# Batched embedding lookup, weighted pairwise interactions and a three-layer top network

A Trainium2 kernel in raw Bass, and a series of changes to it. Each change is traced through the code, then its result is given.

The batch runs as 8 tiles of 256 rows; Pool gathers two fields per phase into `stage`, PE transposes them, and ACT and DVE split each embedding into a rounded part and a remainder in `moving`. Each tile has 64 items: PE forms products with `k_halves` in `t_ps`, DVE multiplies them by `e_t` into `prod`, and PE sums items two at a time into one of two `z_ps` banks, which ACT copies to `z_sb`. Before and during the first tile the kernel matrix is also loaded by SP in 16 loads, rounded by ACT and completed by DVE or Pool in 31 pieces. The MLP of a tile runs in seven steps during items 1 to 7 of the next tile; the last tile's runs after its items. Every engine follows its own program, and counting semaphores such as `moving_ready`, `half_multiplied`, `items_summed` and `z_stored` order the engines.

## The inputs

The reference program's inputs, by name, type and shape:

~~~text
dense_ctx: float32 [2048, 16]
ids: int32 [2048, 32]
tbl_0: float32 [1250, 64]
tbl_1: float32 [1250, 64]
tbl_2: float32 [1000, 64]
tbl_3: float32 [12500, 64]
tbl_4: float32 [125000, 64]
tbl_5: float32 [1250, 64]
tbl_6: float32 [1000, 64]
tbl_7: float32 [1250, 64]
tbl_8: float32 [1250, 64]
tbl_9: float32 [125000, 64]
tbl_10: float32 [1000, 64]
tbl_11: float32 [12500, 64]
tbl_12: float32 [1000, 64]
tbl_13: float32 [1000, 64]
tbl_14: float32 [125000, 64]
tbl_15: float32 [1000, 64]
tbl_16: float32 [1000, 64]
tbl_17: float32 [12500, 64]
tbl_18: float32 [1250, 64]
tbl_19: float32 [1000, 64]
tbl_20: float32 [12500, 64]
tbl_21: float32 [1000, 64]
tbl_22: float32 [1250, 64]
tbl_23: float32 [1000, 64]
tbl_24: float32 [1000, 64]
tbl_25: float32 [1000, 64]
tbl_26: float32 [1250, 64]
tbl_27: float32 [1250, 64]
tbl_28: float32 [12500, 64]
tbl_29: float32 [12500, 64]
tbl_30: float32 [1000, 64]
tbl_31: float32 [1000, 64]
W_top1: float32 [512, 512]
b_top1: float32 [512]
W_top2: float32 [512, 256]
b_top2: float32 [256]
W_top3: float32 [256, 1]
L0_rec_kernel: float32 [64, 496, 64]
~~~

## The kernel

This version passes the check below.

~~~python
from contextlib import ExitStack
import numpy as np
import concourse.bass as bass
from concourse import mybir
F32 = mybir.dt.float32
F32R = mybir.dt.float32r
I32 = mybir.dt.int32
U32 = mybir.dt.uint32
ALU = mybir.AluOpType
ACT = mybir.ActivationFunctionType
BATCH, FIELDS, DIM, DENSE = 2048, 32, 64, 16
H1, H2 = 512, 256
PAIRS = FIELDS * (FIELDS - 1) // 2
PHASES = FIELDS // 2
N = 256
SUBS = N // 128
TILES = BATCH // N
K_COLS = PAIRS * DIM
PIECE = 1024
PIECES = K_COLS // PIECE
K_LOADS = (PIECES + 1) // 2
Z_BLOCKS = (PAIRS + DENSE) // 128
H1_BLOCKS, H2_BLOCKS = H1 // 128, H2 // 128
MLP_STEPS = H1_BLOCKS + H2_BLOCKS + 1
MLP_AT = {n + 1: n for n in range(MLP_STEPS)}
STAGE_SLOTS = 8
MOVING_SLOTS = 4
T_SLOTS = 2
PROD_SLOTS = 4
SUM_LAG = 3
K_SLOTS = 5
def plan():
    k_order, at = [], {}
    for m in range(PHASES):
        at[(2 * m, 2 * m + 1)] = len(k_order) * DIM
        k_order.append((2 * m, 2 * m + 1))
        for k in ([m - 1] if m % 2 else []) + list(range(m - m % 2)):
            for c in (2 * m, 2 * m + 1):
                for r in (2 * k, 2 * k + 1):
                    at[(r, c)] = len(k_order) * DIM
                    k_order.append((r, c))
    items = []
    for m in range(PHASES):
        if m % 2:
            chunks = [(at[(2 * m - 2, c)], 2 * DIM, c) for c in (2 * m, 2 * m + 1)]
            chunks += [(at[(2 * n, 2 * n + 1)], DIM, 2 * n + 1) for n in (m - 1, m)]
            items.append({"m": m, "k": m - 1, "tail": m // 2, "chunks": chunks})
        for k in range(0, m - 1, 2):
            chunks = [(at[(2 * kk, c)], 2 * DIM, c) for kk in (k, k + 1) for c in (2 * m, 2 * m + 1)]
            items.append({"m": m, "k": k, "tail": None, "chunks": chunks})
    def pair_row(r, c):
        return r * (FIELDS - 1) - r * (r - 1) // 2 + c - r - 1
    z_rows = [None] * (PAIRS + DENSE)
    per_bank = 2 * len(items) // Z_BLOCKS
    for i, item in enumerate(items):
        bank, s = divmod(i, per_bank)
        for q, (_, columns, c) in enumerate(item["chunks"]):
            row = 128 * (2 * bank + s % 2) + 32 * q + 2 * (s // 2)
            if columns == DIM:
                z_rows[row] = pair_row(c - 1, c)
                z_rows[row + 1] = PAIRS + 2 * item["tail"] + q - 2
            else:
                k = item["k"] + (q // 2 if item["tail"] is None else 0)
                z_rows[row] = pair_row(2 * k, c)
                z_rows[row + 1] = pair_row(2 * k + 1, c)
    assert sorted(z_rows) == list(range(PAIRS + DENSE))
    return [pair_row(r, c) for r, c in k_order], items, z_rows
HALVES = (slice(0, 64), slice(64, 128))
K_ORDER, ITEM_LIST, Z_ROWS = plan()
ITEMS = len(ITEM_LIST)
Z_BANKS = Z_BLOCKS // 2
ITEMS_PER_BANK = ITEMS // Z_BANKS
FIRST_ITEM = [next(i for i, x in enumerate(ITEM_LIST) if x["m"] >= m) for m in range(PHASES)]
LAST_ITEM = [max(i for i, x in enumerate(ITEM_LIST) if m in {c // 2 for _, _, c in x["chunks"]})
             for m in range(PHASES)]
LAST_USE = [max(i for i, x in enumerate(ITEM_LIST) if k in (x["k"], x["k"] + 1))
            for k in range(PHASES)]
TAIL_ITEM = [i for i, x in enumerate(ITEM_LIST) if x["tail"] is not None]
EARLY = 4
PREPARE = {i: [] for i in range(ITEMS + 1)}
for _p in range(EARLY, PHASES):
    PREPARE[max(LAST_ITEM[_p - MOVING_SLOTS] + 1, FIRST_ITEM[_p] - 6, _p - 3)].append((0, _p))
for _p in range(EARLY - 1):
    PREPARE[FIRST_ITEM[PHASES - 1] + 2 + 2 * _p].append((1, _p))
PREPARE[ITEMS].append((1, EARLY - 1))
FIRST_EARLY = 2
PREPARE_FIRST = {i: [] for i in range(ITEMS + 1)}
for _p in range(FIRST_EARLY, PHASES):
    PREPARE_FIRST[max(LAST_ITEM[_p - MOVING_SLOTS] + 1 if _p >= MOVING_SLOTS else 0,
                      FIRST_ITEM[_p] - min(6, _p // 2))].append((0, _p))
for _i in PREPARE:
    PREPARE_FIRST[_i] += [x for x in PREPARE[_i] if x[0]]
def last_piece(i):
    return max(col + width - 1 for col, width, _ in ITEM_LIST[i]["chunks"]) // PIECE
K_LEAD = 14
K_AHEAD = 3
K_EARLY = {-2: 5, -1: 3, 0: 1, FIRST_ITEM[2]: 2, FIRST_ITEM[3]: 2, FIRST_ITEM[4]: 1,
           FIRST_ITEM[5]: 1, FIRST_ITEM[6]: 1, FIRST_ITEM[7]: 1}
K_LOWER_AT = {i: [] for i in range(-2, ITEMS)}
_place = [i for i, n in K_EARLY.items() for _ in range(n)]
for _piece in range(len(_place), PIECES):
    _first = next(i for i in range(ITEMS) if last_piece(i) >= _piece)
    _place.append(max(_place[-1], _first - K_LEAD))
K_UPPER_AT = {i: [] for i in range(-2, ITEMS)}
for _piece in range(PIECES):
    K_LOWER_AT[_place[_piece]].append(_piece)
    K_UPPER_AT[_place[max(0, _piece - K_AHEAD)]].append(_piece)
K_POOL_AT = {7 + n: [piece] for n, piece in enumerate(range(12, PIECES - 3, 2))}
K_POOL_AT[PHASES - 1] = [PIECES - 3, PIECES - 1]
POOL_PIECES = [piece for pieces in K_POOL_AT.values() for piece in pieces]
assert not any(piece % 2 for piece in POOL_PIECES)
def pool_prepares(last):
    return sum(piece <= last for piece in POOL_PIECES)
def wait_count(engine, semaphore, count):
    if isinstance(count, int) and count <= 0:
        return
    engine.wait_ge(semaphore, count)
def dlrm_tower(nc, ids, tables, kernel, w1, b1, w2, b2, w3, dense, sel_in, ident_in, y_out):
    ctx = ExitStack()
    with ctx:
        def sb(name, shape, dt=F32):
            return ctx.enter_context(nc.sbuf_tensor(name, shape, dt))
        def sem(name):
            return ctx.enter_context(nc.semaphore(name))
        def prod_slot(i):
            return prod[:, i // 2 % (PROD_SLOTS // 2), :, i % 2, :]
        k_halves = sb("k_halves", [128, K_COLS], F32R)
        stage = sb("stage", [128, STAGE_SLOTS, SUBS, 2 * DIM])
        e_t = sb("e_t", [128, PHASES, N])
        moving = sb("moving", [128, MOVING_SLOTS, 2, 2, N], F32R)
        prod = sb("prod", [128, PROD_SLOTS // 2, 4, 2, N])
        k_raw = sb("k_raw", [128, K_SLOTS - 1, PIECE])
        w1_sb = k_raw[:, 0:2, :].rearrange("p a (b n) -> p (a b) n", n=H1)
        w2_sb = k_raw[:, 2].rearrange("p (b n) -> p b n", n=H2)
        z_sb = sb("z_sb", [128, Z_BLOCKS, N])
        h1_sb = sb("h1_sb", [128, H1_BLOCKS, N])
        k_slot = [k_raw[:, s, :] for s in range(K_SLOTS - 1)] + [h1_sb[:].rearrange("p b n -> p (b n)")]
        y_sb = h1_sb[0:1, 0, :]
        h2_sb = sb("h2_sb", [128, H2_BLOCKS, N])
        w3_sb = sb("w3_sb", [128, H2_BLOCKS])
        b1_sb = sb("b1_sb", [128, H1_BLOCKS])
        b2_sb = sb("b2_sb", [128, H2_BLOCKS])
        sel = sb("sel", [128, 94])
        ident = sb("ident", [128, 128])
        idx = sb("idx", [128, 2, 32], I32)
        t_ps = ctx.enter_context(nc.psum_tensor("t_ps", [128, T_SLOTS, 4, N], F32))
        z_ps = ctx.enter_context(nc.psum_tensor("z_ps", [128, Z_BANKS, 2, N], F32))
        e_ps = ctx.enter_context(nc.psum_tensor("e_ps", [128, 512], F32))
        mlp_ps = ctx.enter_context(nc.psum_tensor("mlp_ps", [128, 512], F32))
        ident_loaded = sem("ident_loaded")
        sel_loaded = sem("sel_loaded")
        mlp_weights_loaded = sem("mlp_weights_loaded")
        k_loaded = [sem(f"k_loaded{s}") for s in range(K_SLOTS)]
        k_rounded = sem("k_rounded")
        k_prepared = sem("k_prepared")
        k_prepared_pool = sem("k_prepared_pool")
        idx_loaded = [sem(f"idx_loaded{h}") for h in range(2)]
        first_idx_loaded = sem("first_idx_loaded")
        gathered = [sem(f"gathered{s}") for s in range(STAGE_SLOTS)]
        transposed = sem("transposed")
        upper_ready = sem("upper_ready")
        lower_ready = sem("lower_ready")
        moving_ready = sem("moving_ready")
        dense_loaded = [sem(f"dense_loaded{s}") for s in range(2)]
        half_formed = sem("half_formed")
        half_multiplied = sem("half_multiplied")
        items_summed = sem("items_summed")
        z_stored = sem("z_stored")
        mlp_formed = sem("mlp_formed")
        mlp_stored = sem("mlp_stored")
        y_written = sem("y_written")
        slots_granted = sem("slots_granted")
        def all_tiles(engine, tile):
            tile(0, True, False)
            with engine.Fori(1, TILES - 1) as t:
                tile(t, False, False)
            tile(TILES - 1, False, True)
        def wait_for_k(engine, piece):
            engine.wait_ge(k_prepared, piece + 1 - pool_prepares(piece))
            wait_count(engine, k_prepared_pool, pool_prepares(piece))
        def k_lower(tensor_tensor, prepared, piece):
            here, there = HALVES[piece % 2], HALVES[1 - piece % 2]
            cols = slice(piece * PIECE, (piece + 1) * PIECE)
            tensor_tensor(k_halves[there, cols], k_slot[piece // 2 % K_SLOTS][here],
                          k_halves[here, cols], ALU.subtract).then_inc(prepared, 1)
        block = ctx.enter_context(nc.Block())
        @block.gpsimd
        def _(pool):
            half_pairs = PHASES // 2
            def load_idx(t, half):
                for s in range(STAGE_SLOTS):
                    wait_count(pool, gathered[s], (t * 2 + half - 1) * 64)
                pool.dma_start(idx[:, half, :], ids[t, half]).then_inc(idx_loaded[half], 16)
            def tile(t, first, last):
                for p in range(PHASES):
                    half = p // half_pairs
                    if p % half_pairs == 0:
                        if first and half == 0:
                            pool.wait_ge(first_idx_loaded, 16)
                        else:
                            pool.wait_ge(idx_loaded[half], (t + half) * 16)
                    wait_count(pool, transposed, t * PHASES + p - STAGE_SLOTS + 1)
                    pool.sem_inc(slots_granted, 1)
                    for field in range(2):
                        for sub in range(SUBS):
                            column = (p % half_pairs) * 4 + 2 * field + sub
                            pool.indirect_dma_start(
                                stage[:, p % STAGE_SLOTS, sub, field * DIM:(field + 1) * DIM], None,
                                tables[2 * p + field],
                                bass.IndirectOffsetOnAxis(
                                    ap=idx[:, half, column:column + 1].bitcast(U32), axis=0),
                            ).then_inc(gathered[p % STAGE_SLOTS], 16)
                    if p == half_pairs - 1:
                        load_idx(t, 1)
                    if first:
                        for piece in K_POOL_AT.get(p, []):
                            pool.wait_ge(k_rounded, piece + 1)
                            k_lower(nc.gpsimd.tensor_tensor, k_prepared_pool, piece)
                    if p == PHASES - 1 and not last:
                        load_idx(t + 1, 0)
            all_tiles(pool, tile)
        @block.sync
        def _(sp):
            def load_k(load):
                if load >= K_SLOTS:
                    wait_for_k(sp, 2 * (load - K_SLOTS) + 1)
                partitions = 128 if 2 * load + 1 < PIECES else 64
                sp.dma_start(k_slot[load % K_SLOTS][0:partitions], kernel[load, 0:partitions]
                             ).then_inc(k_loaded[load % K_SLOTS], 16)
            def after_piece(piece):
                if piece % 2 and piece // 2 + K_SLOTS < K_LOADS:
                    load_k(piece // 2 + K_SLOTS)
                if piece == PIECES - 1:
                    wait_for_k(sp, piece)
                    for to, source in ((w1_sb, w1), (w2_sb, w2), (w3_sb[:], w3), (b1_sb[:], b1),
                                       (b2_sb[:], b2)):
                        sp.dma_start(to, source).then_inc(mlp_weights_loaded, 16)
            def load_dense(t, tail):
                i = TAIL_ITEM[tail]
                wait_count(sp, items_summed, t * ITEMS + i - PROD_SLOTS + 1)
                sp.dma_start(prod_slot(i)[DIM:DIM + 1, 2:4, :], dense[t, tail]
                             ).then_inc(dense_loaded[tail % 2], 16)
            def tile(t, first, last):
                for i in range(ITEMS):
                    if first:
                        for piece in K_LOWER_AT[i]:
                            after_piece(piece)
                    if i + 1 in TAIL_ITEM:
                        load_dense(t, TAIL_ITEM.index(i + 1))
                if not last:
                    load_dense(t + 1, 0)
            sp.dma_start(ident[:], ident_in).then_inc(ident_loaded, 16)
            load_k(0)
            load_k(1)
            sp.dma_start(sel[:], sel_in).then_inc(sel_loaded, 16)
            for load in range(2, K_SLOTS):
                load_k(load)
            load_dense(0, 0)
            for piece in K_LOWER_AT[-2] + K_LOWER_AT[-1]:
                after_piece(piece)
            all_tiles(sp, tile)
        @block.tensor
        def _(pe):
            def transpose_pair(t, p):
                g = t * PHASES + p
                uses = 2 * t + p // STAGE_SLOTS + 1
                pe.wait_ge(gathered[p % STAGE_SLOTS], uses * 64)
                wait_count(pe, upper_ready, g)
                for sub in range(SUBS):
                    last = nc.tensor.transpose(e_ps[:, sub * 128:(sub + 1) * 128],
                                               stage[:, p % STAGE_SLOTS, sub, :], ident[:])
                last.then_inc(transposed, 1)
            def form(t, i, first):
                item = ITEM_LIST[i]
                if first:
                    wait_for_k(pe, last_piece(i))
                pe.wait_ge(moving_ready, t * PHASES + item["m"] + 1)
                for q, (col, width, c) in enumerate(item["chunks"]):
                    if q % 2 == 0:
                        wait_count(pe, half_multiplied, 2 * (t * ITEMS + i - T_SLOTS) + q // 2 + 1)
                    for half in range(2):
                        last = nc.tensor.matmul(
                            t_ps[0:width, i % T_SLOTS, q, :], k_halves[:, col:col + width],
                            moving[:, (c // 2) % MOVING_SLOTS, c % 2, half, :],
                            start=(half == 0), stop=(half == 1))
                    if q % 2:
                        last.then_inc(half_formed, 1)
            def sum_two(t, i):
                bank, s = divmod(i, ITEMS_PER_BANK)
                selector = slice(30 - s, 62 - s)
                start, stop = s == 0, s == ITEMS_PER_BANK - 2
                two = prod[:, i // 2 % (PROD_SLOTS // 2)]
                pe.wait_ge(half_multiplied, 2 * (t * ITEMS + i + 2))
                tails = [ITEM_LIST[i + j]["tail"] for j in range(2)]
                for tail in tails:
                    if tail is not None:
                        pe.wait_ge(dense_loaded[tail % 2],
                                   (t * (len(TAIL_ITEM) // 2) + tail // 2 + 1) * 16)
                if start:
                    wait_count(pe, z_stored, (t - 1) * Z_BANKS + bank + 1)
                for q in range(4):
                    if q < 2 or tails == [None, None]:
                        last = nc.tensor.matmul(z_ps[32 * q:32 * q + 32, bank], sel[:, selector],
                                                two[:, q], start=start, stop=stop)
                        continue
                    out = z_ps[32 * q:32 * q + 32, bank]
                    if start:
                        nc.tensor.matmul(out.rearrange("p j (a n) -> p (j a) n", n=128), sel[:, 62:94],
                                         ident[:].unsqueeze(1).to_broadcast([128, 2 * SUBS, 128]),
                                         start=True, stop=False)
                    for j, tail in enumerate(tails):
                        rows = 128 if tail is None else DIM + 1
                        last = nc.tensor.matmul(out[:, j, :], sel[0:rows, selector],
                                                two[0:rows, q, j, :], start=False,
                                                stop=stop and j == 1)
                last.then_inc(items_summed, 2)
            def mlp_step(t, n, final=False):
                if n == 0:
                    pe.wait_ge(mlp_weights_loaded, 5 * 16)
                    pe.wait_ge(z_stored, (t + 1) * Z_BANKS)
                elif final:
                    stored = n if n in (H1_BLOCKS, MLP_STEPS - 1) else n - 1
                    wait_count(pe, mlp_stored, t * MLP_STEPS + stored)
                else:
                    pe.wait_ge(mlp_stored, t * MLP_STEPS + n)
                ps = e_ps if final and n % 2 else mlp_ps
                if n < H1_BLOCKS:
                    out, source, blocks = ps[:, 0:N], z_sb, Z_BLOCKS
                    weights = w1_sb[:, :, n * 128:(n + 1) * 128]
                elif n < MLP_STEPS - 1:
                    j = n - H1_BLOCKS
                    out, source, blocks = ps[:, 0:N], h1_sb, H1_BLOCKS
                    weights = w2_sb[:, :, j * 128:(j + 1) * 128]
                else:
                    out, source, blocks = ps[0:1, 0:N], h2_sb, H2_BLOCKS
                    weights = w3_sb[:].unsqueeze(2)
                for b in range(blocks):
                    last = nc.tensor.matmul(out, weights[:, b, :], source[:, b, :], start=(b == 0),
                                            stop=(b == blocks - 1))
                last.then_inc(mlp_formed, 1)
            def tile(t, first, last):
                for i in range(ITEMS + 1):
                    for ahead, p in (PREPARE_FIRST if first else PREPARE)[i]:
                        if not (last and ahead):
                            transpose_pair(t + ahead, p)
                    if i < ITEMS:
                        form(t, i, first)
                        if i == 0 and not first:
                            sum_two(t - 1, ITEMS - 2)
                        elif i % 2 and i > 1:
                            sum_two(t, i - SUM_LAG)
                        if i in MLP_AT and not first:
                            mlp_step(t - 1, MLP_AT[i])
            pe.wait_ge(ident_loaded, 16)
            for p in range(FIRST_EARLY):
                transpose_pair(0, p)
            pe.wait_ge(sel_loaded, 16)
            all_tiles(pe, tile)
            sum_two(TILES - 1, ITEMS - 2)
            pe.wait_ge(upper_ready, TILES * PHASES)
            for n in range(MLP_STEPS):
                mlp_step(TILES - 1, n, final=True)
        @block.vector
        def _(dve):
            def prepare_k(i):
                for piece in K_LOWER_AT[i]:
                    if piece not in POOL_PIECES:
                        dve.wait_ge(k_rounded, piece + 1)
                        k_lower(nc.vector.tensor_tensor, k_prepared, piece)
            def e_lower(t, p):
                dve.wait_ge(upper_ready, t * PHASES + p + 1)
                for field, here in enumerate(HALVES):
                    done = nc.vector.tensor_tensor(
                        moving[here, p % MOVING_SLOTS, field, 1, :], e_t[here, p, :],
                        moving[here, p % MOVING_SLOTS, field, 0, :], ALU.subtract)
                done.then_inc(lower_ready, 1)
            def multiply(t, i):
                item = ITEM_LIST[i]
                k, slot, target = item["k"], i % T_SLOTS, prod_slot(i)
                wait_count(dve, items_summed, t * ITEMS + i - PROD_SLOTS + 1)
                for h in range(2):
                    dve.wait_ge(half_formed, 2 * (t * ITEMS + i) + h + 1)
                    if h == 0 or item["tail"] is None:
                        nc.vector.tensor_tensor(
                            target[:, 2 * h:2 * h + 2, :], t_ps[:, slot, 2 * h:2 * h + 2, :],
                            e_t[:, k + h:k + h + 1, :].to_broadcast([128, 2, N]), ALU.mult
                        ).then_inc(half_multiplied, 1)
                    else:
                        nc.vector.tensor_tensor(
                            target[0:DIM, 2:4, :], t_ps[0:DIM, slot, 2:4, :], e_t[0:DIM, k:k + 2, :],
                            ALU.mult).then_inc(half_multiplied, 1)
            def prepare(t, i, first, last):
                for ahead, p in (PREPARE_FIRST if first else PREPARE)[i]:
                    if not (last and ahead):
                        e_lower(t + ahead, p)
            def tile(t, first, last):
                for i in range(ITEMS):
                    if first:
                        prepare(t, i, first, last)
                        prepare_k(i)
                    multiply(t, i)
                    if not first:
                        prepare(t, i, first, last)
                prepare(t, ITEMS, first, last)
            for p in range(FIRST_EARLY):
                prepare_k(p - FIRST_EARLY)
                e_lower(0, p)
            all_tiles(dve, tile)
        @block.scalar
        def _(act):
            def k_upper(piece):
                load = piece // 2
                act.wait_ge(k_loaded[load % K_SLOTS], (load // K_SLOTS + 1) * 16)
                here = HALVES[piece % 2]
                nc.scalar.copy(k_halves[here, piece * PIECE:(piece + 1) * PIECE],
                               k_slot[load % K_SLOTS][here]).then_inc(k_rounded, 1)
            def e_upper(t, p):
                act.wait_ge(transposed, t * PHASES + p + 1)
                if not isinstance(t, int) or t > 0:
                    act.wait_ge(half_multiplied, 2 * ((t - 1) * ITEMS + LAST_USE[p] + 1))
                nc.scalar.copy(e_t[:, p, :], e_ps[:, 0:N])
                before = t if p >= MOVING_SLOTS else t - 1
                wait_count(act, half_formed, 2 * (before * ITEMS + LAST_ITEM[p - MOVING_SLOTS] + 1))
                for field, here in enumerate(HALVES):
                    done = nc.scalar.copy(moving[here, p % MOVING_SLOTS, field, 0, :],
                                          e_ps[here, 0:N])
                done.then_inc(upper_ready, 1)
            def e_across(t, p):
                act.wait_ge(lower_ready, t * PHASES + p + 1)
                for field, here in enumerate(HALVES):
                    done = nc.scalar.copy(moving[HALVES[1 - field], p % MOVING_SLOTS, field],
                                          moving[here, p % MOVING_SLOTS, field])
                done.then_inc(moving_ready, 1)
            def store_z(t, bank):
                act.wait_ge(items_summed, t * ITEMS + (bank + 1) * ITEMS_PER_BANK)
                nc.scalar.copy(z_sb[:, 2 * bank:2 * bank + 2, :], z_ps[:, bank]).then_inc(z_stored, 1)
            def mlp_step(t, n, final=False):
                act.wait_ge(mlp_formed, t * MLP_STEPS + n + 1)
                ps = e_ps if final and n % 2 else mlp_ps
                if n < H1_BLOCKS:
                    nc.scalar.activation(h1_sb[:, n, :], ps[:, 0:N], ACT.Relu,
                                         bias=b1_sb[:, n:n + 1]).then_inc(mlp_stored, 1)
                elif n < MLP_STEPS - 1:
                    j = n - H1_BLOCKS
                    nc.scalar.activation(h2_sb[:, j, :], ps[:, 0:N], ACT.Relu,
                                         bias=b2_sb[:, j:j + 1]).then_inc(mlp_stored, 1)
                else:
                    nc.scalar.copy(y_sb, ps[0:1, 0:N]).then_inc(mlp_stored, 1)
                    act.wait_ge(mlp_stored, (t + 1) * MLP_STEPS)
                    act.dma_start(y_out[t], y_sb).then_inc(y_written, 16)
            def tile(t, first, last):
                for i in range(ITEMS + 1):
                    for ahead, p in (PREPARE_FIRST if first else PREPARE)[i]:
                        if not (last and ahead):
                            e_upper(t + ahead, p)
                            e_across(t + ahead, p)
                    if first and i < ITEMS:
                        for piece in K_UPPER_AT[i]:
                            k_upper(piece)
                    bank, s = divmod(i - SUM_LAG + 1, ITEMS_PER_BANK)
                    if s == 0 and bank > 0:
                        store_z(t, bank - 1)
                    if i == 0 and not first:
                        store_z(t - 1, Z_BANKS - 1)
                    if i in MLP_AT and not first:
                        mlp_step(t - 1, MLP_AT[i])
                if not first:
                    act.wait_ge(y_written, t * 16)
            act.dma_start(idx[:, 0, :], ids[0, 0]).then_inc(first_idx_loaded, 16)
            for p in range(FIRST_EARLY):
                for piece in K_UPPER_AT[p - FIRST_EARLY]:
                    k_upper(piece)
                e_upper(0, p)
                e_across(0, p)
            all_tiles(act, tile)
            store_z(TILES - 1, Z_BANKS - 1)
            for n in range(MLP_STEPS):
                mlp_step(TILES - 1, n, final=True)
            act.wait_ge(y_written, TILES * 16)
def kernel(**inputs):
    import concourse.bacc as bacc
    from concourse.bass_utils import run_bass_kernel_spmd
    nc = bacc.Bacc("TRN2", target_bir_lowering=False, num_devices=1)
    arrays = {}
    def give(name, array):
        array = np.ascontiguousarray(array)
        arrays[name] = array
        return nc.dram_tensor(name, array.shape, mybir.dt.from_np(array.dtype),
                              kind="ExternalInput").ap()
    ids = np.asarray(inputs["ids"]).reshape(TILES, SUBS, 128, 2, PHASES // 2, 2)
    ids = give("ids_in", ids.transpose(0, 3, 2, 4, 5, 1).reshape(TILES, 2, 128, 32))
    tables = [give(f"table_{f}", inputs[f"tbl_{f}"]) for f in range(FIELDS)]
    k = np.asarray(inputs["L0_rec_kernel"])[:, K_ORDER, :].reshape(DIM, PIECES, PIECE)
    k = np.concatenate([k, k[:, :2 * K_LOADS - PIECES]], axis=1).transpose(1, 0, 2)
    k = give("kernel_in", k.reshape(K_LOADS, 2 * DIM, PIECE))
    w1 = give("w1_in", np.asarray(inputs["W_top1"])[Z_ROWS].reshape(Z_BLOCKS, 128, H1).transpose(1, 0, 2))
    b1 = give("b1_in", np.asarray(inputs["b_top1"]).reshape(H1_BLOCKS, 128).T)
    w2 = give("w2_in", np.asarray(inputs["W_top2"]).reshape(H1_BLOCKS, 128, H2).transpose(1, 0, 2))
    b2 = give("b2_in", np.asarray(inputs["b_top2"]).reshape(H2_BLOCKS, 128).T)
    w3 = give("w3_in", np.asarray(inputs["W_top3"]).reshape(H2_BLOCKS, 128).T)
    dense = np.asarray(inputs["dense_ctx"]).reshape(TILES, N, DENSE // 2, 2)
    dense = give("dense_in", dense.transpose(0, 2, 3, 1).reshape(TILES, DENSE // 2, 1, 2, N))
    sel = np.zeros((128, 94), np.float32)
    sel[0:64, 30] = 1.0
    sel[64:128, 31] = 1.0
    sel = give("sel_in", sel)
    ident = give("ident_in", np.eye(128, dtype=np.float32))
    y = nc.dram_tensor("y_out", (TILES, 1, N), F32, kind="ExternalOutput").ap()
    dlrm_tower(nc, ids, tables, k, w1, b1, w2, b2, w3, dense, sel, ident, y)
    result = run_bass_kernel_spmd(nc, [arrays], core_ids=[0])
    return result.results[0]["y_out"].reshape(BATCH, 1)
~~~

## The check

Each version is built for the chip and then run in the instruction-level simulator with its race detector on. The run must end, and the outputs must be finite and agree with the reference within bounds. A version can fail by a data race (a PSUM bank conflict among them), a semaphore race, a deadlock, NaN or inf, wrong values, a read of memory that it has not written, or a refusal by the build. The simulator fills memory that was never written with NaN and refuses most reads of bytes that still belong to an earlier tile.

## Change 1, to the kernel above

~~~diff
--- before.py
+++ after.py
@@ -79,7 +79,7 @@
 EARLY = 4
 PREPARE = {i: [] for i in range(ITEMS + 1)}
 for _p in range(EARLY, PHASES):
-    PREPARE[max(LAST_ITEM[_p - MOVING_SLOTS] + 1, FIRST_ITEM[_p] - 6, _p - 3)].append((0, _p))
+    PREPARE[max(LAST_ITEM[_p - MOVING_SLOTS] + 1, FIRST_ITEM[_p] - 6, 2 * _p - 7)].append((0, _p))
 for _p in range(EARLY - 1):
     PREPARE[FIRST_ITEM[PHASES - 1] + 2 + 2 * _p].append((1, _p))
 PREPARE[ITEMS].append((1, EARLY - 1))
@@ -87,7 +87,7 @@
 PREPARE_FIRST = {i: [] for i in range(ITEMS + 1)}
 for _p in range(FIRST_EARLY, PHASES):
     PREPARE_FIRST[max(LAST_ITEM[_p - MOVING_SLOTS] + 1 if _p >= MOVING_SLOTS else 0,
-                      FIRST_ITEM[_p] - min(6, _p // 2))].append((0, _p))
+                      FIRST_ITEM[_p] - min(6, (_p + 1) // 2))].append((0, _p))
 for _i in PREPARE:
     PREPARE_FIRST[_i] += [x for x in PREPARE[_i] if x[0]]
 def last_piece(i):
@@ -449,21 +449,29 @@
                     act.wait_ge(mlp_stored, (t + 1) * MLP_STEPS)
                     act.dma_start(y_out[t], y_sb).then_inc(y_written, 16)
             def tile(t, first, last):
+                waiting = []
                 for i in range(ITEMS + 1):
-                    for ahead, p in (PREPARE_FIRST if first else PREPARE)[i]:
-                        if not (last and ahead):
-                            e_upper(t + ahead, p)
-                            e_across(t + ahead, p)
+                    now = [(t + ahead, p) for ahead, p in (PREPARE_FIRST if first else PREPARE)[i]
+                           if not (last and ahead)]
+                    for which in now:
+                        e_upper(*which)
+                        if first and i < ITEMS:
+                            e_across(*which)
+                    bank, s = divmod(i - SUM_LAG + 1, ITEMS_PER_BANK)
+                    if s == 0 and bank > 0:
+                        store_z(t, bank - 1)
+                    if i == ITEMS and not last:
+                        store_z(t, Z_BANKS - 1)
+                    for which in waiting:
+                        e_across(*which)
+                    waiting = [] if first and i < ITEMS else now
                     if first and i < ITEMS:
                         for piece in K_UPPER_AT[i]:
                             k_upper(piece)
-                    bank, s = divmod(i - SUM_LAG + 1, ITEMS_PER_BANK)
-                    if s == 0 and bank > 0:
-                        store_z(t, bank - 1)
-                    if i == 0 and not first:
-                        store_z(t - 1, Z_BANKS - 1)
                     if i in MLP_AT and not first:
                         mlp_step(t - 1, MLP_AT[i])
+                for which in waiting:
+                    e_across(*which)
                 if not first:
                     act.wait_ge(y_written, t * 16)
             act.dma_start(idx[:, 0, :], ids[0, 0]).then_inc(first_idx_loaded, 16)
~~~

ACT holds most `e_across` calls back by one item, stores a tile's last z bank at `i == ITEMS` instead of in the next tile, and two preparation schedules shift. Two things are to be checked: whether each deferred `e_across` raises `moving_ready` before ACT blocks on work needing it, and whether `sum_two(t, ITEMS - 2)` can complete without anything ACT issues after `store_z(t, Z_BANKS - 1)`.

After tile 0, `PREPARE` places phases 4 to 15 at items 1, 3, 5, 7, 10, 14, 19, 24, 30, 36, 43 and 50, and the next tile's phases 0 to 3 at 58, 60, 62 and 64. Slots are two or more apart, so each `e_across` at the following item, or at the tile's end for phase 3, precedes the next `e_upper`. Phase 4 is raised at item 2 and used from item 4, phase 5 at 4 and used from 6, phase 15 at 51 and used from 56. `e_upper` of phase 8 at item 10 waits for item 6 to be formed, which needs phase 5. Tile 0 below item 64 still calls `e_across` at once. The first place holds.

`store_z(t, 1)` waits for `items_summed` at `64t + 64`. PE reaches `sum_two(t, 62)` after `form(t + 1, 0)`, which needs next-tile phases 0 and 1, raised by item 61. Its `half_multiplied` count comes from `multiply(t, 63)`, which DVE issues before phase 3's `e_lower`. PE's phase 3 transpose needs Pool's gathers and, from ACT, phase 2's `e_upper`, issued at 62. The `e_across` behind `store_z` serves item 2 onward, so no circle forms.

Verdict: it passes the check.

Result: the version passed the check.

## Change 2, to the kernel above

~~~diff
--- before.py
+++ after.py
@@ -140,7 +140,7 @@
         w3_sb = sb("w3_sb", [128, H2_BLOCKS])
         b1_sb = sb("b1_sb", [128, H1_BLOCKS])
         b2_sb = sb("b2_sb", [128, H2_BLOCKS])
-        sel = sb("sel", [128, 94])
+        sel = sb("sel", [128, 62])
         ident = sb("ident", [128, 128])
         idx = sb("idx", [128, 2, 32], I32)
         t_ps = ctx.enter_context(nc.psum_tensor("t_ps", [128, T_SLOTS, 4, N], F32))
@@ -305,14 +305,12 @@
                         continue
                     out = z_ps[32 * q:32 * q + 32, bank]
                     if start:
-                        nc.tensor.matmul(out.rearrange("p j (a n) -> p (j a) n", n=128), sel[:, 62:94],
-                                         ident[:].unsqueeze(1).to_broadcast([128, 2 * SUBS, 128]),
-                                         start=True, stop=False)
+                        nc.tensor.matmul(out, sel[0:DIM, selector], two[0:DIM, q], start=True,
+                                         stop=False)
                     for j, tail in enumerate(tails):
-                        rows = 128 if tail is None else DIM + 1
-                        last = nc.tensor.matmul(out[:, j, :], sel[0:rows, selector],
-                                                two[0:rows, q, j, :], start=False,
-                                                stop=stop and j == 1)
+                        rows = slice(DIM if start else 0, 128 if tail is None else DIM + 1)
+                        last = nc.tensor.matmul(out[:, j, :], sel[rows, selector], two[rows, q, j, :],
+                                                start=False, stop=stop and j == 1)
                 last.then_inc(items_summed, 2)
             def mlp_step(t, n, final=False):
                 if n == 0:
@@ -500,7 +498,7 @@
     w3 = give("w3_in", np.asarray(inputs["W_top3"]).reshape(H2_BLOCKS, 128).T)
     dense = np.asarray(inputs["dense_ctx"]).reshape(TILES, N, DENSE // 2, 2)
     dense = give("dense_in", dense.transpose(0, 2, 3, 1).reshape(TILES, DENSE // 2, 1, 2, N))
-    sel = np.zeros((128, 94), np.float32)
+    sel = np.zeros((128, 62), np.float32)
     sel[0:64, 30] = 1.0
     sel[64:128, 31] = 1.0
     sel = give("sel_in", sel)
~~~

In `sum_two`, the zero-writing matmul that opens a bank with a tail item becomes a matmul over rows `0:DIM`, the following matmuls start at row `DIM`, and `sel` narrows. Two things are to be checked: whether matmuls on different row ranges write the same `z_ps` bank and quadrant one after another, and whether each valid row of `two` is summed exactly once.

`z_ps[32 * q:32 * q + 32, bank]` is 512 fp32 columns, one whole PSUM bank in one quadrant. The only opening pair with a tail is items 0 and 1, where `tails` is `[0, None]`. At `q` 2 PE first issues the opener with `sel[0:DIM, selector]`, 64 rows starting at partition 0, over all 512 columns. Then `j == 0` reads row 64 alone, and `j == 1` reads `slice(64, 128)`, 64 rows starting at partition 64, into columns 256 to 511. Every wait of `sum_two` stands above this loop.

The TensorE page of the Trainium skill has tiles of different row groups run concurrently, about 4 ns apart, so program order does not keep the opener and `j == 1` apart. Both are 64 rows by 32 columns and write partitions 64 to 95 of the same bank; its PSUM page names such a pair a collision.

As arithmetic the second place holds: rows 0 to 63 are taken by the opener, then row 64 for the tail and rows 64 to 127 for its partner. The race is met at `q` 2 of `sum_two(0, 0)`.

Verdict: it fails with a data race.

Result: the version failed with a data race.

~~~text
PsumBankConflict: PSUM bank conflict (core 0): PE WRITE(z_ps) and the earlier PE WRITE(z_ps) both use PSUM bank 4, partitions 64-95, and nothing orders them: the earlier instruction is PE instruction #45 and engine PE is only synchronized with PE instructions through #24. PSUM collision: two Tensor Engine matmuls from different row tiles (stationary operands at SBUF partitions 0 and 64, tiling mode 64x32) write the same PSUM bank quadrant (partitions 64-95 and 64-95) without ordering. The PE array runs different row tiles of one tiling mode concurrently; on trn2 this is NRT error 1004 (PSUM_COLLISION) at 4 or more fp32 columns per matmul and silently wrong sums at 1-2 columns. Order the two with a semaphore wait, or put them on different banks. (neuron-cc's scheduler fences such pairs, in a pass concourse does not run; Tile serializes the accesses to each PSUM bank.)
[cut]
~~~

## Change 3, on top of change 1

~~~diff
--- before.py
+++ after.py
@@ -87,7 +87,7 @@
 PREPARE_FIRST = {i: [] for i in range(ITEMS + 1)}
 for _p in range(FIRST_EARLY, PHASES):
     PREPARE_FIRST[max(LAST_ITEM[_p - MOVING_SLOTS] + 1 if _p >= MOVING_SLOTS else 0,
-                      FIRST_ITEM[_p] - min(6, (_p + 1) // 2))].append((0, _p))
+                      FIRST_ITEM[_p] - min(6, _p // 2))].append((0, _p))
 for _i in PREPARE:
     PREPARE_FIRST[_i] += [x for x in PREPARE[_i] if x[0]]
 def last_piece(i):
@@ -105,7 +105,7 @@
 for _piece in range(PIECES):
     K_LOWER_AT[_place[_piece]].append(_piece)
     K_UPPER_AT[_place[max(0, _piece - K_AHEAD)]].append(_piece)
-K_POOL_AT = {7 + n: [piece] for n, piece in enumerate(range(12, PIECES - 3, 2))}
+K_POOL_AT = {6 + n: [piece] for n, piece in enumerate(range(10, PIECES - 3, 2))}
 K_POOL_AT[PHASES - 1] = [PIECES - 3, PIECES - 1]
 POOL_PIECES = [piece for pieces in K_POOL_AT.values() for piece in pieces]
 assert not any(piece % 2 for piece in POOL_PIECES)
~~~

The odd phases of `PREPARE_FIRST` mostly move one item later, and piece 10's `k_lower` moves from the vector engine to Pool at phase 6. Two things are to be checked: whether Pool's wait for `k_rounded` at phase 6 can be met without gathers it issues later, and whether `wait_for_k` counts piece 10 under `k_prepared_pool` for every waiter.

For tile 0, `wait_count(pool, transposed, t * PHASES + p - STAGE_SLOTS + 1)` waits for nothing up to phase 7, so Pool issues gathers 0 to 6 and then waits for `k_rounded` at 11. ACT rounds pieces 0 to 7 under `K_UPPER_AT[-2]` and 8 to 10 under `K_UPPER_AT[-1]`. Between them stand only `e_upper(0, 0)` and `e_across(0, 0)`, fed by gather 0 and by DVE after pieces 0 to 4. Piece 10 arrives with load 5, which SP issues once pieces 0 and 1 are prepared. Gather 7 is needed by none of this. Moving phases 3, 5, 7, 9 and 11 to items 1, 4, 9, 16 and 25 still precedes their first items 2, 6, 12, 20 and 30.

`POOL_PIECES` now starts with 10, and both `prepare_k` and `pool_prepares` read that list. DVE skips 10. Item 21, the first to use it, waits for `k_prepared` 10 and `k_prepared_pool` 1; load 10, which refills its slot, waits for 11 and 1. The last wait asks for 20 and 11, which add up to 31 pieces.

Verdict: it passes the check.

Result: the version passed the check.
